# A change to a kernel

A Trainium2 kernel in Tile. Each change is traced through the code before it is run; then its result is given, and at the end why.

## The inputs

From the reference program:

~~~python
kernel_name = 'mk_decoder_postln_d1_seqx_r2_0a5fe8'
~~~

The reference program's inputs, by name, type and shape:

~~~text
x: float32 [16, 256, 512]
ctx_1024: float32 [16, 256, 512]
L0_attn_norm_w: float32 [512]
L0_attn_in_proj_w: float32 [2320, 512]
L0_attn_conv_w: float32 [1280, 4]
L0_attn_conv_b: float32 [1280]
L0_attn_dt_bias: float32 [16]
L0_attn_A_log: float32 [16]
L0_attn_D: float32 [16]
L0_attn_ssm_norm_w: float32 [1024]
L0_attn_out_proj_w: float32 [512, 1024]
L0_attn_post_norm_w: float32 [512]
L0_attn_gate_w: float32 [1376, 512]
L0_attn_up_w: float32 [1376, 512]
L0_attn_down_w: float32 [512, 1376]
L0_xattn_Wq: float32 [512, 512]
L0_xattn_bq: float32 [512]
L0_xattn_Wk: float32 [512, 512]
L0_xattn_bk: float32 [512]
L0_xattn_Wv: float32 [512, 512]
L0_xattn_bv: float32 [512]
L0_xattn_Wo: float32 [512, 512]
L0_xattn_bo: float32 [512]
L0_ffn_w1: float32 [2048, 512]
L0_ffn_b1: float32 [2048]
L0_ffn_w2: float32 [512, 2048]
L0_ffn_b2: float32 [512]
~~~

## The kernel

This version passes the check below. Parts that the changes do not touch are left out, as marked.

~~~python
from contextlib import ExitStack
import concourse.bass as bass
import concourse.tile as tile
from concourse import mybir
from concourse.masks import make_identity
from concourse._compat import with_exitstack
F32 = mybir.dt.float32
F16 = mybir.dt.float16
F8 = mybir.dt.float8e4
AF = mybir.ActivationFunctionType
ALU = mybir.AluOpType
AX = mybir.AxisListType
PSUM = bass.MemoryType.PSUM
DRAM = bass.MemoryType.DRAM
D = 512
DI = 1024
NH = 16
E_IN = 2320
INTER = 1376
FT = (INTER + 127) // 128
HF = 2048
WS = 64.0
INV = 1.0 / WS
GRID = 24576.0
A_MIN = -120.0
@with_exitstack
def decoder(ctx: ExitStack, tc: tile.TileContext, T, out, nb=16, dbg=None, parts="ABC"):
    nc = tc.nc
    act = nc.scalar.activation
    vec = nc.vector
    pool = nc.gpsimd
    mm = nc.tensor.matmul
    NT = nb * 256
    const = ctx.enter_context(tc.tile_pool(name="const", bufs=1))
    dram = ctx.enter_context(tc.tile_pool(name="dram", bufs=1, space=DRAM))
    rows = ctx.enter_context(tc.tile_pool(name="drows", bufs=4, space=DRAM))
    ident = const.tile([128, 128], F32, name="ident")
    make_identity(nc, ident)
    tri = const.tile([128, 256], F32, name="tri")
# ... lines 40 to 42 left out
    ones = const.tile([128, 128], F32, name="ones")
    pool.memset(ones, 1.0)
    mhalf = const.tile([128, 4], F32, name="mhalf")
    pool.memset(mhalf, -0.5)
    def bcast(ap, p):
        return bass.AP(tensor=ap.tensor, offset=ap.offset, ap=[[0, p]] + [list(d) for d in ap.ap])
    def vecload(name, cols):
        t = const.tile([128, cols], F32, name=f"v_{name}")
        nc.sync.dma_start(out=t, in_=T[name])
        return t
    def scaled(src, cols, name):
        t = const.tile([128, cols], F32, name=name)
        vec.tensor_scalar(t, src, WS, None, ALU.mult)
        return t
    def split_w(hi, lo, src, k, c0, c1, stage, scale):
        n = min(128, src.shape[0] - k * 128)
        st = stage.tile([128, 1024], F32, name="wst")
        w = c1 - c0
        nc.sync.dma_start(out=st[:n, :w], in_=src[k * 128:k * 128 + n, c0:c1])
        sc = scale if isinstance(scale, float) else scale[:n, k:k + 1]
        act(hi[:n, k, c0:c1], st[:n, :w], AF.Copy, scale=sc)
        vec.scalar_tensor_tensor(lo[:n, k, c0:c1], st[:n, :w], sc, hi[:n, k, c0:c1],
                                 ALU.mult, ALU.subtract)
    def rsqrt(dst, src, n, mul, eps):
        pool.tensor_scalar(dst, src, mul, eps, ALU.mult, ALU.add)
        pool.tensor_tensor(dst, dst, mhalf[:, :n], ALU.pow)
    def mm3(ps, ah, al, bh, bl, first, last):
        mm(ps, ah, bh, start=first, stop=False)
        mm(ps, ah, bl, start=False, stop=False)
        mm(ps, al, bh, start=False, stop=last)
    h1d = dram.tile([NT, D], F32, name="h1d")
    u2d = dram.tile([2, NT, D], F16, name="u2d")
    x1d = dram.tile([NT, D], F32, name="x1d")
    if "A" in parts:
        with ExitStack() as es:
            wp = es.enter_context(tc.tile_pool(name="wA", bufs=1))
            stg = es.enter_context(tc.tile_pool(name="stA", bufs=2))
            wk = es.enter_context(tc.tile_pool(name="wkA", bufs=2))
            sm = es.enter_context(tc.tile_pool(name="smA", bufs=2))
            ps = es.enter_context(tc.tile_pool(name="psA", bufs=2, space=PSUM))
# ... lines 83 to 87 left out
            cws = const.tile([128, 10, 4], F32, name="cws")
# ... lines 89 to 91 left out
            dtb = const.tile([128, 2, NH], F32, name="dtb")
            aexp = const.tile([128, 2, NH], F32, name="aexp")
# ... lines 94 to 96 left out
            aneg = const.tile([128, 2, NH], F32, name="aneg")
# ... lines 98 to 100 left out
            amod = const.tile([128, 2, NH], F32, name="amod")
            vec.tensor_scalar(amod, aneg, -1e30, None, ALU.max)
            gmask = const.tile([128, 384], F32, name="gmask")
            vec.tensor_copy(gmask[:, 0:256], tri)
            vec.tensor_copy(gmask[:, 256:384], tri[:, 0:128])
            wih = wp.tile([128, 4, E_IN], F16, name="wih")
            wil = wp.tile([128, 4, E_IN], F16, name="wil")
            for c0, c1 in ((1024, 2048), (2048, 2320), (0, 1024)):
                for k in range(4):
                    split_w(wih, wil, T["in_proj_wT"], k, c0, c1, stg, nws)
            woh = wp.tile([128, 8, D], F16, name="woh")
            wol = wp.tile([128, 8, D], F16, name="wol")
            for k in range(8):
                split_w(woh, wol, T["out_proj_wT"], k, 0, D, stg, sws)
            for b in range(nb):
                tok = slice(b * 256, b * 256 + 256)
                xb = wk.tile([128, 2, D], F32, name="xb")
                nc.sync.dma_start(out=xb, in_=T["x"][tok].rearrange("(j p) d -> p j d", p=128))
                ss = sm.tile([128, 2], F32, name="ss")
                junk = wk.tile([128, D], F32, name="junk", bufs=1)
                for j in range(2):
                    act(junk, xb[:, j], AF.Square, accum_out=ss[:, j:j + 1])
                r = sm.tile([128, 2], F32, name="r")
                rsqrt(r, ss, 2, 1.0 / D, 1e-6)
                ut = wk.tile([128, 2, 2, D], F16, name="ut", bufs=1)
                uT = wk.tile([128, 2, 4, 256], F16, name="uT")
# ... lines 127 to 133 left out
                uh, ul = uT[:, 0], uT[:, 1]
                pdt = ps.tile([128, 2, NH], F32, name="pdt", tag="sm", bufs=1)
# ... lines 136 to 140 left out
                v = sm.tile([128, 2, NH], F32, name="v")
                vec.scalar_tensor_tensor(v, pdt, INV, dtb, ALU.mult, ALU.add)
                ev = sm.tile([128, 2, NH], F32, name="ev")
                act(ev, v, AF.Abs)
                act(ev, ev, AF.Exp, scale=-1.0)
                uu = sm.tile([128, 2, NH], F32, name="uu")
                vec.tensor_scalar(uu, ev, 1.0, None, ALU.add)
                ln = sm.tile([128, 2, NH], F32, name="ln")
                act(ln, uu, AF.Ln)
                dm = sm.tile([128, 2, NH], F32, name="dm")
                vec.tensor_scalar(dm, uu, -1.0, 1e-30, ALU.add, ALU.max)
                rc = sm.tile([128, 2, NH], F32, name="rc")
# ... lines 153 to 157 left out
                dt = sm.tile([128, 2, NH], F32, name="dt")
                vec.scalar_tensor_tensor(dt, v, 0.0, ln, ALU.max, ALU.add)
                aa = sm.tile([128, 2, 2, NH], F32, name="aa")
                at = sm.tile([128, 2, NH], F32, name="at")
                vec.scalar_tensor_tensor(at, dt, 1.0, aneg, ALU.min, ALU.mult)
                am = sm.tile([128, 2, NH], F32, name="am")
# ... lines 164 to 166 left out
                ag = sm.tile([128, 2, NH], F32, name="ag")
                vec.tensor_scalar(ag, at, GRID, None, ALU.add)
                vec.tensor_scalar(aa[:, :, 0], ag, GRID, None, ALU.subtract)
                vec.tensor_tensor(aa[:, :, 1], at, aa[:, :, 0], ALU.subtract)
                pcs = ps.tile([128, 2, 2 * NH], F32, name="pcs", tag="sm", bufs=1)
                aaf = aa.rearrange("p j s h -> p j (s h)")
                mm(pcs[:, 0], tri[:, 0:128], aaf[:, 0], start=True, stop=True)
                mm(pcs[:, 1], tri[:, 0:128], aaf[:, 1], start=True, stop=False)
                mm(pcs[:, 1], ones, aaf[:, 0], start=False, stop=True)
                nhi = sm.tile([128, 2, NH], F32, name="nhi")
                vec.tensor_scalar(nhi, pcs[:, :, 0:NH], -1.0, None, ALU.mult)
                wsc = sm.tile([128, 2, NH], F32, name="wsc")
                act(wsc, pcs[:, :, NH:2 * NH], AF.Exp, scale=-1.0)
                vec.tensor_tensor(wsc, wsc, dt, ALU.mult)
                prw = ps.tile([2 * NH, 256], F32, name="prw", tag="sm", bufs=1)
                mm(prw, aaf[:, 0], tri, start=True, stop=False)
                mm(prw[:, 128:256], aaf[:, 1], tri[:, 0:128], start=False, stop=True)
                rw = sm.tile([2 * NH, 2, 256], F32, name="rw", bufs=1)
                vec.tensor_copy(rw[:, 0], prw)
                act(rw[:, 1], prw, AF.Exp)
                rd = rows.tile([2 * NH, 256], F32, name="rd")
                nc.sync.dma_start(out=rd[0:NH], in_=rw[0:NH, 0])
                nc.sync.dma_start(out=rd[NH:2 * NH], in_=rw[NH:2 * NH, 1])
                hiBs = []
                for hh in range(4):
                    hiB = wk.tile([128, 4, 256], F32, name="hiB", bufs=5)
                    nc.sync.dma_start(out=hiB, in_=bcast(rd[hh * 4:hh * 4 + 4], 128))
                    hiBs.append(hiB)
                elB = wk.tile([128, 8, 256], F32, name="elB", bufs=1)
                rde = rd[NH:2 * NH].rearrange("(i e) t -> e i t", e=2)
                for e in range(2):
                    nc.sync.dma_start(out=elB[e * 64:e * 64 + 64], in_=bcast(rde[e], 64))
                xcs = []
                bc = wk.tile([128, 2, 256], F32, name="bc")
                for mp in (8, 4, 5, 6, 7):
                    pm = ps.tile([128, 2, 256], F32, name="pm", tag="mm", bufs=3)
                    for q in range(2):
                        m = mp * 2 + q
                        for k in range(4):
                            mm3(pm[:, q], wih[:, k, m * 128:m * 128 + 128],
                                wil[:, k, m * 128:m * 128 + 128], uh[:, k], ul[:, k],
                                k == 0, k == 3)
                    acc = wk.tile([128, 2, 256], F32, name="acc")
                    for q in range(2):
                        c = mp * 2 + q - 8
                        act(acc[:, q], pm[:, q], AF.Identity, scale=cws[:, c, 3:4], bias=cb[:, c:c + 1])
                        for s in range(1, 4):
                            vec.scalar_tensor_tensor(acc[:, q, s:], pm[:, q, :256 - s],
                                                     cws[:, c, 3 - s:4 - s], acc[:, q, s:],
                                                     ALU.mult, ALU.add)
                    if mp == 8:
                        dst = bc
                    else:
                        dst = wk.tile([128, 2, 256], F32, name="xc", bufs=5)
                        xcs.append(dst)
                    act(dst, acc, AF.Silu)
                szs = []
                for mp in range(4):
                    pm = ps.tile([128, 2, 256], F32, name="pm", tag="mm", bufs=3)
                    for q in range(2):
                        m = mp * 2 + q
                        for k in range(4):
                            mm3(pm[:, q], wih[:, k, m * 128:m * 128 + 128],
                                wil[:, k, m * 128:m * 128 + 128], uh[:, k], ul[:, k],
                                k == 0, k == 3)
                    sz = wk.tile([128, 2, 256], F32, name="sz", bufs=6)
                    act(sz, pm, AF.Silu, scale=INV)
                    szs.append(sz)
                pg = ps.tile([128, 384], F32, name="pg", tag="t", bufs=2)
                mm(pg[:, 0:256], bc[:, 0, 0:128], bc[:, 1], start=True, stop=True)
                mm(pg[:, 256:384], bc[:, 0, 128:256], bc[:, 1, 128:256], start=True, stop=True)
                gm = wk.tile([128, 384], F32, name="gm", bufs=1)
                vec.tensor_tensor(gm, pg, gmask, ALU.mult)
                xss = []
                for gq in range(2):
                    xs = wk.tile([128, 2, 512], F32, name="xs", bufs=2)
                    xss.append(xs)
                    for j in range(2):
                        pt = ps.tile([128, 4, 128], F32, name="pt", tag="t", bufs=2)
                        for q in range(4):
                            nc.tensor.transpose(pt[:, q], xcs[gq * 2 + q // 2][:, q % 2, j * 128:j * 128 + 128], ident)
                        w = wsc[:, j, gq * 8:gq * 8 + 8].unsqueeze(2).broadcast_to([128, 8, 64])
                        vec.tensor_tensor(
                            xs[:, j].rearrange("p (h d) -> p h d", d=64),
                            pt.rearrange("p a (h d) -> p (a h) d", d=64), w, ALU.mult)
                gTs = []
                sq = wk.tile([128, 2, 256], F32, name="sq", bufs=1)
                for i2 in range(4):
                    py = ps.tile([128, 2, 256], F32, name="py", tag="y", bufs=2)
                    hiB = hiBs[i2]
                    for q in range(2):
                        ee = wk.tile([128, 2, 384], F32, name="ee", bufs=4)
                        for e in range(2):
                            h = i2 * 4 + q * 2 + e
                            for j in range(2):
                                tj = slice(j * 128, j * 128 + 128)
                                pool.tensor_scalar(ee[:, e, j * 256:j * 256 + 128], hiB[:, q * 2 + e, tj],
                                                   nhi[:, j, h:h + 1], 0.0, ALU.add, ALU.min)
                            act(ee[:, e, 128:256], hiB[:, q * 2 + e, 128:256], AF.Exp,
                                bias=nhi[:, 0, h:h + 1])
                        ed = ee.rearrange("p e (j t) -> p e j t", t=128)[:, :, 0:3:2]
                        act(ed, ed, AF.Exp)
                        vec.tensor_tensor(ee, ee, gm.unsqueeze(1).broadcast_to([128, 2, 384]), ALU.mult)
                        for e in range(2):
                            h = i2 * 4 + q * 2 + e
                            pp = slice(e * 64, e * 64 + 64)
                            hc = slice((h % 8) * 64, (h % 8) * 64 + 64)
                            mm(py[pp, q], xss[h // 8][:, 0, hc], ee[:, e, 0:256], start=True, stop=False)
                            mm(py[pp, q, 128:256], xss[h // 8][:, 1, hc], ee[:, e, 256:384],
                               start=False, stop=True)
                    t1 = wk.tile([128, 2, 256], F32, name="t1")
                    vec.tensor_tensor(t1, py, elB[:, i2 * 2:i2 * 2 + 2], ALU.mult)
                    for q in range(2):
                        i = i2 * 2 + q
                        vec.scalar_tensor_tensor(t1[:, q], xcs[i2][:, q], dsk[:, i:i + 1], t1[:, q],
                                                 ALU.mult, ALU.add)
                    g = wk.tile([128, 2, 256], F32, name="g")
                    vec.scalar_tensor_tensor(g.rearrange("p a t -> p (a t)"),
                                             t1.rearrange("p a t -> p (a t)"), WS,
                                             szs[i2].rearrange("p a t -> p (a t)"),
                                             ALU.mult, ALU.mult)
                    gT = wk.tile([128, 2, 2, 256], F16, name="gT", bufs=6)
                    gTs.append(gT)
                    gh = gT[:, 0]
                    act(gh, g, AF.Copy)
                    vec.tensor_tensor(gT[:, 1], g, gh, ALU.subtract)
                    if i2 == 0:
                        pool.tensor_tensor(sq, g, g, ALU.mult)
                    else:
                        g2 = wk.tile([128, 2, 256], F32, name="g2", bufs=1)
                        pool.tensor_tensor(g2, g, g, ALU.mult)
                        pool.tensor_tensor(sq, sq, g2, ALU.add)
                pss = ps.tile([128, 2], F32, name="pss", tag="sm", bufs=1)
# ... lines 300 to 303 left out
                ssg = sm.tile([128, 2], F32, name="ssg")
                vec.tensor_copy(ssg, pss)
                rg = sm.tile([128, 2], F32, name="rg")
                rsqrt(rg, ssg, 2, 1.0 / (DI * WS * WS), 1e-6)
                pool.tensor_scalar(rg, rg, INV * INV, None, ALU.mult)
                h1 = wk.tile([128, 2, D], F32, name="h1", bufs=1)
                ss2 = sm.tile([128, 2], F32, name="ss2")
                for j in range(2):
                    tj = slice(j * 128, j * 128 + 128)
                    po = ps.tile([128, D], F32, name="po", tag="mm", bufs=3)
                    for k in range(8):
                        mm3(po, gTs[k // 2][:, 0, k % 2, tj], gTs[k // 2][:, 1, k % 2, tj], woh[:, k], wol[:, k], k == 0, k == 7)
                    vec.scalar_tensor_tensor(h1[:, j], po, rg[:, j:j + 1], xb[:, j], ALU.mult, ALU.add)
                    act(junk, h1[:, j], AF.Square, accum_out=ss2[:, j:j + 1])
                nc.sync.dma_start(out=h1d[tok].rearrange("(j p) d -> p j d", p=128), in_=h1)
                r2 = sm.tile([128, 2], F32, name="r2")
                rsqrt(r2, ss2, 2, 1.0 / D, 1e-6)
                u2 = wk.tile([128, 2, 2, D], F16, name="u2", bufs=1)
# ... lines 322 to 327 left out
                if dbg is not None:
                    nc.sync.dma_start(out=dbg["h1"][tok].rearrange("(j p) d -> p j d", p=128), in_=h1)
    NB2 = max(1, nb // 2)
    def layer_norm(sm, dst, src):
        st = sm.tile([128, 6], F32, name="bnst")
        vec.bn_stats(st, src)
        mv = sm.tile([128, 2], F32, name="bnmv")
        vec.bn_aggr(mv, st)
        rs = sm.tile([128, 2], F32, name="lnrs")
        rsqrt(rs[:, 0:1], mv[:, 1:2], 1, 1.0, 1e-5)
        vec.scalar_tensor_tensor(rs[:, 1:2], mv[:, 0:1], -1.0, rs[:, 0:1], ALU.mult, ALU.mult)
        act(dst, src, AF.Identity, scale=rs[:, 0:1], bias=rs[:, 1:2])
    if "M" in parts:
        with ExitStack() as es:
            wp = es.enter_context(tc.tile_pool(name="wM", bufs=1))
            stg = es.enter_context(tc.tile_pool(name="stM", bufs=2))
            wk = es.enter_context(tc.tile_pool(name="wkM", bufs=2))
            sm = es.enter_context(tc.tile_pool(name="smM", bufs=4))
            ps = es.enter_context(tc.tile_pool(name="psM", bufs=2, space=PSUM))
            pw = vecload("post_norm_w", 4)
            pws = scaled(pw, 4, "pws")
            wgh = wp.tile([128, 4, INTER], F16, name="wgh")
            wgl = wp.tile([128, 4, INTER], F16, name="wgl")
            wuh = wp.tile([128, 4, INTER], F16, name="wuh")
            wul = wp.tile([128, 4, INTER], F16, name="wul")
            for c0, c1 in ((0, 688), (688, INTER)):
# ... lines 354 to 356 left out
            wdh = wp.tile([128, FT, D], F16, name="wdh")
            wdl = wp.tile([128, FT, D], F16, name="wdl")
            for k in range(FT):
                split_w(wdh, wdl, T["down_wT"], k, 0, D, stg, WS)
            for b in range(NB2):
                tok = slice(b * 512, b * 512 + 512)
                uT = wk.tile([128, 2, 4, 512], F16, name="uTm")
                for i in range(2):
                    nc.sync.dma_start(out=uT[:, i], in_=u2d[i, tok], transpose=True)
                xb = wk.tile([128, 4, D], F32, name="xbm")
                hb = wk.tile([128, 4, D], F32, name="hbm")
# ... lines 368 to 371 left out
                hT = wk.tile([128, 2, FT, 512], F16, name="hT")
                for m in range(FT):
                    n = min(128, INTER - m * 128)
                    mc = slice(m * 128, m * 128 + n)
                    pgt = ps.tile([128, 512], F32, name="pgt", tag="g", bufs=3)
                    pup = ps.tile([128, 512], F32, name="pup", tag="u", bufs=3)
# ... lines 378 to 380 left out
                    sg = wk.tile([128, 512], F32, name="sg")
                    act(sg[:n], pgt[:n], AF.Silu, scale=INV)
                    hh = wk.tile([128, 512], F32, name="hh")
# ... lines 384 to 386 left out
                for j in range(4):
                    tj = slice(j * 128, j * 128 + 128)
                    pd = ps.tile([128, D], F32, name="pd", tag="d", bufs=2)
# ... lines 390 to 397 left out
    if "C" in parts:
        src1 = T["x1in"] if "x1in" in T else x1d
        with ExitStack() as es:
            wp = es.enter_context(tc.tile_pool(name="wC", bufs=1))
            stg = es.enter_context(tc.tile_pool(name="stC", bufs=2))
            wk = es.enter_context(tc.tile_pool(name="wkC", bufs=1))
            sm = es.enter_context(tc.tile_pool(name="smC", bufs=4))
            ps = es.enter_context(tc.tile_pool(name="psC", bufs=1, space=PSUM))
            qd = es.enter_context(tc.tile_pool(name="qd", bufs=2, space=DRAM))
            SC = float(1.0 / (32.0 ** 0.5))
            W = {}
            for nme in ("Wk", "Wv", "Wq", "Wo"):
                hi = wp.tile([128, 4, D], F16, name=nme + "h")
                lo = wp.tile([128, 4, D], F16, name=nme + "l")
# ... lines 412 to 414 left out
            w1h = wp.tile([128, 4, HF], F16, name="w1h")
            w1l = wp.tile([128, 4, HF], F16, name="w1l")
            for c0 in (0, 1024):
                for k in range(4):
                    split_w(w1h, w1l, T["w1T"], k, c0, c0 + 1024, stg, WS)
            w2q = wp.tile([128, 16, D], F8, name="w2q")
            for k in range(16):
                st = stg.tile([128, 1024], F32, name="wst")
# ... lines 423 to 428 left out
            bvb = wp.tile([128, D], F32, name="bvb")
            nc.sync.dma_start(out=bvb, in_=bcast(T["bv"], 128))
            bob = wp.tile([128, D], F32, name="bob")
            nc.sync.dma_start(out=bob, in_=bcast(T["bo"], 128))
            b2b = wp.tile([128, D], F32, name="b2b")
            nc.sync.dma_start(out=b2b, in_=bcast(T["b2"], 128))
            b2q = wp.tile([128, D], F16, name="b2q")
            vec.tensor_copy(b2q, b2b, saturate=False)
            NST = 2
            qst = [wp.tile([98, NH, 256], F16, name=f"qst{i}") for i in range(NST)]
            kst = [wp.tile([98, NH, 256], F16, name=f"kst{i}") for i in range(NST)]
            for i in range(NST):
                pool.memset(kst[i][96:98], 1.0)
            def split_T(src, hi_lo, xT, j):
                vec.tensor_copy(hi_lo[:, 0], src)
                pool.tensor_tensor(hi_lo[:, 1], src, hi_lo[:, 0], ALU.subtract)
                for i in range(2):
                    nc.sync.dma_start(out=xT[:, i, :, j * 128:j * 128 + 128], in_=hi_lo[:, i], transpose=True)
            for b in range(NB2):
                tok = slice(b * 512, b * 512 + 512)
                x1 = wk.tile([128, 4, D], F32, name="x1", bufs=1)
                nc.sync.dma_start(out=x1, in_=src1[tok].rearrange("(j p) d -> p j d", p=128))
                cT = wk.tile([128, 2, 4, 512], F16, name="cT")
                for k in range(4):
                    cf = wk.tile([128, 512], F32, name="cf", bufs=2)
# ... lines 454 to 456 left out
                xT = wk.tile([128, 2, 4, 512], F16, name="xT", tag="xT")
                for j in range(4):
                    hl = wk.tile([128, 2, D], F16, name="hl", bufs=2)
                    split_T(x1[:, j], hl, xT, j)
                kd = qd.tile([2, D, 512], F16, name="kd")
                qqd = qd.tile([2, D, 512], F16, name="qqd")
                for nme, aT, bia, sc, dd in (("Wk", cT, bks, INV, kd), ("Wq", xT, bqs, SC * INV, qqd)):
                    wh, wl = W[nme]
                    for m in range(4):
                        pp = ps.tile([128, 512], F32, name="pp", tag="mm", bufs=2)
# ... lines 467 to 469 left out
                        qf = wk.tile([128, 512], F32, name="qf", bufs=2)
                        vec.tensor_scalar(qf, pp, sc, bia[:, m:m + 1], ALU.mult, ALU.add)
                        qh = wk.tile([128, 2, 512], F16, name="qh", bufs=2)
# ... lines 473 to 475 left out
                vv = wk.tile([128, 4, D], F32, name="vv")
                for j in range(4):
                    tj = slice(j * 128, j * 128 + 128)
                    pp = ps.tile([128, 512], F32, name="pp", tag="mm", bufs=2)
# ... lines 480 to 482 left out
                aT = wk.tile([128, 2, 4, 512], F16, name="aT")
                for s in range(2):
# ... lines 485 to 491 left out
                    mx = sm.tile([128, 2, NH], F32, name="mx", bufs=2)
                    nm = sm.tile([128, 2, NH], F32, name="nm", bufs=2)
                    su = sm.tile([128, 2, NH], F32, name="su", bufs=2)
                    pnm = ps.tile([NH, 256], F32, name="pnm", tag="av", bufs=2)
                    for j in range(2):
                        tj = slice(j * 128, j * 128 + 128)
                        for h4 in range(4):
                            sc4 = ps.tile([128, 4, 256], F32, name="sc4", tag="sc", bufs=2)
# ... lines 500 to 504 left out
                            for h in range(4):
                                hh = h4 * 4 + h
                                jk = wk.tile([128, 256], F16, name="jk", bufs=2)
# ... lines 508 to 512 left out
                    nr = sm.tile([NH, 2, 256], F16, name="nr", bufs=2)
                    act(nr[:, 0], pnm, AF.Copy)
                    vec.tensor_tensor(nr[:, 1], pnm, nr[:, 0], ALU.subtract)
                    nrd = rows.tile([2, NH, 256], F16, name="nrd")
                    nc.sync.dma_start(out=nrd.rearrange("i h t -> h i t"), in_=nr)
                    nc.sync.dma_start(out=qs[96:98], in_=nrd)
                    for h4 in range(4):
                        pa = ps.tile([128, 256], F32, name="pa", tag="av", bufs=2)
                        for j in range(2):
                            tj = slice(j * 128, j * 128 + 128)
                            st4 = ps.tile([128, 4, 256], F32, name="st4", tag="sc", bufs=2)
                            for h in range(4):
                                mm(st4[:, h], ks[:, h4 * 4 + h, tj], qs[:, h4 * 4 + h], start=True, stop=True)
                            pT = wk.tile([128, 4, 256], F32, name="pT", bufs=3)
# ... lines 527 to 532 left out
                xT2 = wk.tile([128, 2, 4, 512], F16, name="xT2", tag="xT")
                for j in range(4):
                    tj = slice(j * 128, j * 128 + 128)
                    pool.tensor_tensor(x1[:, j], x1[:, j], bob, ALU.add)
                    pp = ps.tile([128, 512], F32, name="pp", tag="mm", bufs=2)
# ... lines 538 to 541 left out
                    hl = wk.tile([128, 2, D], F16, name="hl", bufs=2)
# ... lines 543 to 545 left out
                hq = wk.tile([128, 16, 512], F8, name="hq")
                for m in range(16):
                    pp = ps.tile([128, 512], F32, name="pp", tag="mm", bufs=2)
# ... lines 549 to 552 left out
                for j in range(4):
                    tj = slice(j * 128, j * 128 + 128)
                    pp = ps.tile([128, 512], F32, name="pp", tag="mm", bufs=2)
                    for k in range(16):
                        mm(pp, hq[:, k, tj], w2q[:, k], start=(k == 0), stop=(k == 15))
                    oq = wk.tile([128, D], F16, name="oq", bufs=2)
# ... lines 559 to 566 left out
    def col(a, n):
        return f(a.reshape(n, 128).T)
# ... lines 569 to 596 left out
def kernel(**inputs):
# ... lines 598 to 602 left out
    T = {}
    for name, a in arrays.items():
        T[name] = nc.dram_tensor(name, a.shape, mybir.dt.from_np(a.dtype), kind="ExternalInput").ap()
    out = nc.dram_tensor("out", (4096, D), F32, kind="ExternalOutput").ap()
    with tile.TileContext(nc) as tc:
        decoder(tc, T, out, parts="AMC")
# ... lines 609 to 611 left out
~~~

## The check

Each version is built for the chip and then run in the instruction-level simulator with its race detector on. The run must end, and the outputs must be finite and agree with the reference within bounds. A version can fail by a data race, a semaphore race, a deadlock, NaN or inf, wrong values, a read of memory that it has not written, or a refusal by the build. The simulator fills memory that was never written with NaN and refuses most reads of bytes that still belong to an earlier tile. Tile gives a tile its slot at its first write; tiles of one tag take their slots in the order in which the code first writes them, while other ready work may be reordered; a deadlock over slots is found when the kernel is built.

## Change 1, to the kernel above

~~~diff
--- before.py
+++ after.py
@@ -1,4 +1,4 @@
-from contextlib import ExitStack
+from contextlib import ExitStack, nullcontext
 import concourse.bass as bass
 import concourse.tile as tile
 from concourse import mybir
@@ -56,7 +56,7 @@
         return t
     def split_w(hi, lo, src, k, c0, c1, stage, scale):
         n = min(128, src.shape[0] - k * 128)
-        st = stage.tile([128, 1024], F32, name="wst")
+        st = stage.tile([128, 512], F32, name="wst")
         w = c1 - c0
         nc.sync.dma_start(out=st[:n, :w], in_=src[k * 128:k * 128 + n, c0:c1])
         sc = scale if isinstance(scale, float) else scale[:n, k:k + 1]
@@ -103,16 +103,24 @@
             gmask = const.tile([128, 384], F32, name="gmask")
             vec.tensor_copy(gmask[:, 0:256], tri)
             vec.tensor_copy(gmask[:, 256:384], tri[:, 0:128])
+            lnd = const.tile([128, 1], F32, name="lnd")
+            pool.memset(lnd, 1.0)
+            dsk64 = scaled(dsk, 8, "dsk64")
             wih = wp.tile([128, 4, E_IN], F16, name="wih")
             wil = wp.tile([128, 4, E_IN], F16, name="wil")
-            for c0, c1 in ((1024, 2048), (2048, 2320), (0, 1024)):
-                for k in range(4):
-                    split_w(wih, wil, T["in_proj_wT"], k, c0, c1, stg, nws)
             woh = wp.tile([128, 8, D], F16, name="woh")
             wol = wp.tile([128, 8, D], F16, name="wol")
-            for k in range(8):
-                split_w(woh, wol, T["out_proj_wT"], k, 0, D, stg, sws)
-            for b in range(nb):
+            def weights_in():
+                for c0, c1 in ((2048, 2320), (1024, 1536), (0, 512), (1536, 2048), (512, 1024)):
+                    for k in range(4):
+                        split_w(wih, wil, T["in_proj_wT"], k, c0, c1, stg, nws)
+                for k in range(8):
+                    split_w(woh, wol, T["out_proj_wT"], k, 0, D, stg, sws)
+            S = [dict() for _ in range(nb)]
+            last = {"silu": None, "exp": None}
+            def after(key):
+                return tc.issue_after(last[key].ins) if last[key] is not None else nullcontext()
+            def norm(b):
                 tok = slice(b * 256, b * 256 + 256)
                 xb = wk.tile([128, 2, D], F32, name="xb")
                 nc.sync.dma_start(out=xb, in_=T["x"][tok].rearrange("(j p) d -> p j d", p=128))
@@ -123,7 +131,7 @@
                 r = sm.tile([128, 2], F32, name="r")
                 rsqrt(r, ss, 2, 1.0 / D, 1e-6)
                 ut = wk.tile([128, 2, 2, D], F16, name="ut", bufs=1)
-                uT = wk.tile([128, 2, 4, 256], F16, name="uT")
+                uT = wk.tile([128, 2, 4, 256], F16, name="uT", bufs=3)
                 for j in range(2):
                     act(ut[:, 0, j], xb[:, j], AF.Copy, scale=r[:, j:j + 1])
                     vec.scalar_tensor_tensor(ut[:, 1, j], xb[:, j], r[:, j:j + 1], ut[:, 0, j],
@@ -131,7 +139,9 @@
                     for i in range(2):
                         nc.sync.dma_start(out=uT[:, i, :, j * 128:j * 128 + 128], in_=ut[:, i, j],
                                           transpose=True)
-                uh, ul = uT[:, 0], uT[:, 1]
+                S[b]["u"] = (uT[:, 0], uT[:, 1])
+            def steps1(b):
+                uh, ul = S[b]["u"]
                 pdt = ps.tile([128, 2, NH], F32, name="pdt", tag="sm", bufs=1)
                 for j in range(2):
                     tj = slice(j * 128, j * 128 + 128)
@@ -142,11 +152,13 @@
                 vec.scalar_tensor_tensor(v, pdt, INV, dtb, ALU.mult, ALU.add)
                 ev = sm.tile([128, 2, NH], F32, name="ev")
                 act(ev, v, AF.Abs)
-                act(ev, ev, AF.Exp, scale=-1.0)
+                ln = sm.tile([128, 2, NH], F32, name="ln")
                 uu = sm.tile([128, 2, NH], F32, name="uu")
-                vec.tensor_scalar(uu, ev, 1.0, None, ALU.add)
-                ln = sm.tile([128, 2, NH], F32, name="ln")
-                act(ln, uu, AF.Ln)
+                with after("silu"):
+                    act(lnd, lnd, AF.Ln)
+                    act(ev, ev, AF.Exp, scale=-1.0)
+                    vec.tensor_scalar(uu, ev, 1.0, None, ALU.add)
+                    act(ln, uu, AF.Ln)
                 dm = sm.tile([128, 2, NH], F32, name="dm")
                 vec.tensor_scalar(dm, uu, -1.0, 1e-30, ALU.add, ALU.max)
                 rc = sm.tile([128, 2, NH], F32, name="rc")
@@ -157,7 +169,7 @@
                 vec.tensor_tensor(ln, ln, dm, ALU.add)
                 dt = sm.tile([128, 2, NH], F32, name="dt")
                 vec.scalar_tensor_tensor(dt, v, 0.0, ln, ALU.max, ALU.add)
-                aa = sm.tile([128, 2, 2, NH], F32, name="aa")
+                aa = sm.tile([128, 2, 2 * NH], F32, name="aa")
                 at = sm.tile([128, 2, NH], F32, name="at")
                 vec.scalar_tensor_tensor(at, dt, 1.0, aneg, ALU.min, ALU.mult)
                 am = sm.tile([128, 2, NH], F32, name="am")
@@ -166,136 +178,153 @@
                 vec.tensor_scalar(at, at, A_MIN, None, ALU.max)
                 ag = sm.tile([128, 2, NH], F32, name="ag")
                 vec.tensor_scalar(ag, at, GRID, None, ALU.add)
-                vec.tensor_scalar(aa[:, :, 0], ag, GRID, None, ALU.subtract)
-                vec.tensor_tensor(aa[:, :, 1], at, aa[:, :, 0], ALU.subtract)
+                vec.tensor_scalar(aa[:, :, 0:NH], ag, GRID, None, ALU.subtract)
+                vec.tensor_tensor(aa[:, :, NH:2 * NH], at, aa[:, :, 0:NH], ALU.subtract)
+                S[b]["aa"], S[b]["dt"] = aa, dt
+            def steps2(b):
+                aa, dt = S[b]["aa"], S[b]["dt"]
                 pcs = ps.tile([128, 2, 2 * NH], F32, name="pcs", tag="sm", bufs=1)
-                aaf = aa.rearrange("p j s h -> p j (s h)")
-                mm(pcs[:, 0], tri[:, 0:128], aaf[:, 0], start=True, stop=True)
-                mm(pcs[:, 1], tri[:, 0:128], aaf[:, 1], start=True, stop=False)
-                mm(pcs[:, 1], ones, aaf[:, 0], start=False, stop=True)
+                mm(pcs[:, 0], tri[:, 0:128], aa[:, 0], start=True, stop=True)
+                mm(pcs[:, 1], tri[:, 0:128], aa[:, 1], start=True, stop=False)
+                mm(pcs[:, 1], ones, aa[:, 0], start=False, stop=True)
                 nhi = sm.tile([128, 2, NH], F32, name="nhi")
                 vec.tensor_scalar(nhi, pcs[:, :, 0:NH], -1.0, None, ALU.mult)
                 wsc = sm.tile([128, 2, NH], F32, name="wsc")
-                act(wsc, pcs[:, :, NH:2 * NH], AF.Exp, scale=-1.0)
-                vec.tensor_tensor(wsc, wsc, dt, ALU.mult)
+                with after("silu"):
+                    act(wsc, pcs[:, :, NH:2 * NH], AF.Exp, scale=-1.0)
+                vec.scalar_tensor_tensor(wsc, wsc, WS, dt, ALU.mult, ALU.mult)
                 prw = ps.tile([2 * NH, 256], F32, name="prw", tag="sm", bufs=1)
-                mm(prw, aaf[:, 0], tri, start=True, stop=False)
-                mm(prw[:, 128:256], aaf[:, 1], tri[:, 0:128], start=False, stop=True)
+                mm(prw, aa[:, 0], tri, start=True, stop=False)
+                mm(prw[:, 128:256], aa[:, 1], tri[:, 0:128], start=False, stop=True)
                 rw = sm.tile([2 * NH, 2, 256], F32, name="rw", bufs=1)
                 vec.tensor_copy(rw[:, 0], prw)
-                act(rw[:, 1], prw, AF.Exp)
+                with after("silu"):
+                    last["exp"] = act(rw[:, 1], prw, AF.Exp)
                 rd = rows.tile([2 * NH, 256], F32, name="rd")
                 nc.sync.dma_start(out=rd[0:NH], in_=rw[0:NH, 0])
                 nc.sync.dma_start(out=rd[NH:2 * NH], in_=rw[NH:2 * NH, 1])
-                hiBs = []
-                for hh in range(4):
-                    hiB = wk.tile([128, 4, 256], F32, name="hiB", bufs=5)
-                    nc.sync.dma_start(out=hiB, in_=bcast(rd[hh * 4:hh * 4 + 4], 128))
-                    hiBs.append(hiB)
-                elB = wk.tile([128, 8, 256], F32, name="elB", bufs=1)
-                rde = rd[NH:2 * NH].rearrange("(i e) t -> e i t", e=2)
+                S[b]["rd"], S[b]["nhi"], S[b]["wsc"] = rd, nhi, wsc
+                S[b]["hiB"], S[b]["elB"] = [], []
+                for g in range(4):
+                    hiB = wk.tile([128, 4, 256], F32, name="hiB", bufs=4)
+                    nc.sync.dma_start(out=hiB, in_=bcast(rd[g * 4:g * 4 + 4], 128))
+                    S[b]["hiB"].append(hiB)
+            def decay(b):
+                nhi = S[b]["nhi"]
+                S[b]["ee"] = []
+                for g in range(4):
+                    hiB = S[b]["hiB"][g]
+                    for q in range(2):
+                        ee = wk.tile([128, 2, 384], F32, name="ee", bufs=8)
+                        for e in range(2):
+                            h = g * 4 + q * 2 + e
+                            for j in range(2):
+                                tj = slice(j * 128, j * 128 + 128)
+                                vec.tensor_scalar(ee[:, e, j * 256:j * 256 + 128], hiB[:, q * 2 + e, tj],
+                                                  nhi[:, j, h:h + 1], 0.0, ALU.add, ALU.min)
+                            with after("silu"):
+                                act(ee[:, e, 128:256], hiB[:, q * 2 + e, 128:256], AF.Exp,
+                                    bias=nhi[:, 0, h:h + 1])
+                        ed = ee.rearrange("p e (j t) -> p e j t", t=128)[:, :, 0:3:2]
+                        with after("silu"):
+                            last["exp"] = act(ed, ed, AF.Exp)
+                        S[b]["ee"].append(ee)
+            def project(b, mp):
+                uh, ul = S[b]["u"]
+                pm = ps.tile([128, 2, 256], F32, name="pm", tag="mm", bufs=4)
+                for q in range(2):
+                    m = mp * 2 + q
+                    for k in range(4):
+                        mm3(pm[:, q], wih[:, k, m * 128:m * 128 + 128],
+                            wil[:, k, m * 128:m * 128 + 128], uh[:, k], ul[:, k], k == 0, k == 3)
+                return pm
+            def conv(b, mp, dst):
+                pm = project(b, mp)
+                acc = wk.tile([128, 2, 256], F32, name="acc", bufs=3)
+                for q in range(2):
+                    c = mp * 2 + q - 8
+                    act(acc[:, q], pm[:, q], AF.Identity, scale=cws[:, c, 3:4], bias=cb[:, c:c + 1])
+                    for s in range(1, 4):
+                        vec.scalar_tensor_tensor(acc[:, q, s:], pm[:, q, :256 - s],
+                                                 cws[:, c, 3 - s:4 - s], acc[:, q, s:],
+                                                 ALU.mult, ALU.add)
+                with after("exp"):
+                    last["silu"] = act(dst, acc, AF.Silu)
+            def mixing(b):
+                bc = wk.tile([128, 2, 256], F32, name="bc")
+                conv(b, 8, bc)
+                pg = ps.tile([128, 384], F32, name="pg", tag="t", bufs=1)
+                mm(pg[:, 0:256], bc[:, 0, 0:128], bc[:, 1], start=True, stop=True)
+                mm(pg[:, 256:384], bc[:, 0, 128:256], bc[:, 1, 128:256], start=True, stop=True)
+                gm = wk.tile([128, 384], F32, name="gm")
+                vec.tensor_tensor(gm, pg, gmask, ALU.mult)
+                S[b]["gm"] = gm
+            def group_in(b, g):
+                xc = wk.tile([128, 2, 256], F32, name="xc", bufs=3)
+                conv(b, 4 + g, xc)
+                pm = project(b, g)
+                sz = wk.tile([128, 2, 256], F32, name="sz", bufs=2)
+                with after("exp"):
+                    last["silu"] = act(sz, pm, AF.Silu, scale=INV)
+                elB = wk.tile([128, 2, 256], F32, name="elB", bufs=2)
+                rde = S[b]["rd"][NH + g * 4:NH + g * 4 + 4].rearrange("(i e) t -> e i t", e=2)
                 for e in range(2):
                     nc.sync.dma_start(out=elB[e * 64:e * 64 + 64], in_=bcast(rde[e], 64))
-                xcs = []
-                bc = wk.tile([128, 2, 256], F32, name="bc")
-                for mp in (8, 4, 5, 6, 7):
-                    pm = ps.tile([128, 2, 256], F32, name="pm", tag="mm", bufs=3)
+                esz = wk.tile([128, 2, 256], F32, name="esz", bufs=2)
+                pool.tensor_tensor(esz, sz, elB, ALU.mult)
+                xdz = wk.tile([128, 2, 256], F32, name="xdz", bufs=2)
+                pool.tensor_tensor(xdz, sz, xc, ALU.mult)
+                S[b][g] = (xc, esz, xdz)
+            def group_out(b, g):
+                xc, esz, xdz = S[b][g]
+                wsc, gm = S[b]["wsc"], S[b]["gm"]
+                pt = ps.tile([128, 2, 2, 128], F32, name="pt", tag="t", bufs=1)
+                for j in range(2):
                     for q in range(2):
-                        m = mp * 2 + q
-                        for k in range(4):
-                            mm3(pm[:, q], wih[:, k, m * 128:m * 128 + 128],
-                                wil[:, k, m * 128:m * 128 + 128], uh[:, k], ul[:, k],
-                                k == 0, k == 3)
-                    acc = wk.tile([128, 2, 256], F32, name="acc")
-                    for q in range(2):
-                        c = mp * 2 + q - 8
-                        act(acc[:, q], pm[:, q], AF.Identity, scale=cws[:, c, 3:4], bias=cb[:, c:c + 1])
-                        for s in range(1, 4):
-                            vec.scalar_tensor_tensor(acc[:, q, s:], pm[:, q, :256 - s],
-                                                     cws[:, c, 3 - s:4 - s], acc[:, q, s:],
-                                                     ALU.mult, ALU.add)
-                    if mp == 8:
-                        dst = bc
-                    else:
-                        dst = wk.tile([128, 2, 256], F32, name="xc", bufs=5)
-                        xcs.append(dst)
-                    act(dst, acc, AF.Silu)
-                szs = []
-                for mp in range(4):
-                    pm = ps.tile([128, 2, 256], F32, name="pm", tag="mm", bufs=3)
-                    for q in range(2):
-                        m = mp * 2 + q
-                        for k in range(4):
-                            mm3(pm[:, q], wih[:, k, m * 128:m * 128 + 128],
-                                wil[:, k, m * 128:m * 128 + 128], uh[:, k], ul[:, k],
-                                k == 0, k == 3)
-                    sz = wk.tile([128, 2, 256], F32, name="sz", bufs=6)
-                    act(sz, pm, AF.Silu, scale=INV)
-                    szs.append(sz)
-                pg = ps.tile([128, 384], F32, name="pg", tag="t", bufs=2)
-                mm(pg[:, 0:256], bc[:, 0, 0:128], bc[:, 1], start=True, stop=True)
-                mm(pg[:, 256:384], bc[:, 0, 128:256], bc[:, 1, 128:256], start=True, stop=True)
-                gm = wk.tile([128, 384], F32, name="gm", bufs=1)
-                vec.tensor_tensor(gm, pg, gmask, ALU.mult)
-                xss = []
-                for gq in range(2):
-                    xs = wk.tile([128, 2, 512], F32, name="xs", bufs=2)
-                    xss.append(xs)
+                        nc.tensor.transpose(pt[:, j, q], xc[:, q, j * 128:j * 128 + 128], ident)
+                xs = wk.tile([128, 2, 4, 64], F32, name="xs")
+                w = wsc[:, :, g * 4:g * 4 + 4].unsqueeze(3).broadcast_to([128, 2, 4, 64])
+                vec.tensor_tensor(xs, pt.rearrange("p j q (e d) -> p j (q e) d", d=64), w, ALU.mult)
+                py = ps.tile([128, 2, 256], F32, name="py", tag="y", bufs=2)
+                for q in range(2):
+                    ee = S[b]["ee"][g * 2 + q]
+                    vec.tensor_tensor(ee, ee, gm.unsqueeze(1).broadcast_to([128, 2, 384]), ALU.mult)
+                    for e in range(2):
+                        pp = slice(e * 64, e * 64 + 64)
+                        mm(py[pp, q], xs[:, 0, q * 2 + e], ee[:, e, 0:256], start=True, stop=False)
+                        mm(py[pp, q, 128:256], xs[:, 1, q * 2 + e], ee[:, e, 256:384], start=False, stop=True)
+                tt = wk.tile([128, 2, 256], F32, name="tt")
+                vec.tensor_tensor(tt, py, esz, ALU.mult)
+                for q in range(2):
+                    i = g * 2 + q
+                    vec.scalar_tensor_tensor(tt[:, q], xdz[:, q], dsk64[:, i:i + 1], tt[:, q],
+                                             ALU.mult, ALU.add)
+                gT = wk.tile([128, 2, 2, 256], F16, name="gT", bufs=5)
+                act(gT[:, 0], tt, AF.Copy)
+                pool.tensor_tensor(gT[:, 1], tt, gT[:, 0], ALU.subtract)
+                if g == 0:
+                    sq = wk.tile([128, 2, 256], F32, name="sq")
+                    S[b]["sq"], S[b]["gT"] = sq, []
+                    pool.tensor_tensor(sq, tt, tt, ALU.mult)
+                else:
+                    sq = S[b]["sq"]
+                    g2 = wk.tile([128, 2, 256], F32, name="g2", bufs=1)
+                    pool.tensor_tensor(g2, tt, tt, ALU.mult)
+                    pool.tensor_tensor(sq, sq, g2, ALU.add)
+                S[b]["gT"].append(gT)
+            def finish(b):
+                tok = slice(b * 256, b * 256 + 256)
+                sq, gTs = S[b]["sq"], S[b]["gT"]
+                pos = []
+                for j in range(2):
+                    po = ps.tile([128, D], F32, name="po", tag="mm", bufs=4)
+                    pos.append(po)
+                for k0, k1 in ((0, 6), (6, 8)):
                     for j in range(2):
-                        pt = ps.tile([128, 4, 128], F32, name="pt", tag="t", bufs=2)
-                        for q in range(4):
-                            nc.tensor.transpose(pt[:, q], xcs[gq * 2 + q // 2][:, q % 2, j * 128:j * 128 + 128], ident)
-                        w = wsc[:, j, gq * 8:gq * 8 + 8].unsqueeze(2).broadcast_to([128, 8, 64])
-                        vec.tensor_tensor(
-                            xs[:, j].rearrange("p (h d) -> p h d", d=64),
-                            pt.rearrange("p a (h d) -> p (a h) d", d=64), w, ALU.mult)
-                gTs = []
-                sq = wk.tile([128, 2, 256], F32, name="sq", bufs=1)
-                for i2 in range(4):
-                    py = ps.tile([128, 2, 256], F32, name="py", tag="y", bufs=2)
-                    hiB = hiBs[i2]
-                    for q in range(2):
-                        ee = wk.tile([128, 2, 384], F32, name="ee", bufs=4)
-                        for e in range(2):
-                            h = i2 * 4 + q * 2 + e
-                            for j in range(2):
-                                tj = slice(j * 128, j * 128 + 128)
-                                pool.tensor_scalar(ee[:, e, j * 256:j * 256 + 128], hiB[:, q * 2 + e, tj],
-                                                   nhi[:, j, h:h + 1], 0.0, ALU.add, ALU.min)
-                            act(ee[:, e, 128:256], hiB[:, q * 2 + e, 128:256], AF.Exp,
-                                bias=nhi[:, 0, h:h + 1])
-                        ed = ee.rearrange("p e (j t) -> p e j t", t=128)[:, :, 0:3:2]
-                        act(ed, ed, AF.Exp)
-                        vec.tensor_tensor(ee, ee, gm.unsqueeze(1).broadcast_to([128, 2, 384]), ALU.mult)
-                        for e in range(2):
-                            h = i2 * 4 + q * 2 + e
-                            pp = slice(e * 64, e * 64 + 64)
-                            hc = slice((h % 8) * 64, (h % 8) * 64 + 64)
-                            mm(py[pp, q], xss[h // 8][:, 0, hc], ee[:, e, 0:256], start=True, stop=False)
-                            mm(py[pp, q, 128:256], xss[h // 8][:, 1, hc], ee[:, e, 256:384],
-                               start=False, stop=True)
-                    t1 = wk.tile([128, 2, 256], F32, name="t1")
-                    vec.tensor_tensor(t1, py, elB[:, i2 * 2:i2 * 2 + 2], ALU.mult)
-                    for q in range(2):
-                        i = i2 * 2 + q
-                        vec.scalar_tensor_tensor(t1[:, q], xcs[i2][:, q], dsk[:, i:i + 1], t1[:, q],
-                                                 ALU.mult, ALU.add)
-                    g = wk.tile([128, 2, 256], F32, name="g")
-                    vec.scalar_tensor_tensor(g.rearrange("p a t -> p (a t)"),
-                                             t1.rearrange("p a t -> p (a t)"), WS,
-                                             szs[i2].rearrange("p a t -> p (a t)"),
-                                             ALU.mult, ALU.mult)
-                    gT = wk.tile([128, 2, 2, 256], F16, name="gT", bufs=6)
-                    gTs.append(gT)
-                    gh = gT[:, 0]
-                    act(gh, g, AF.Copy)
-                    vec.tensor_tensor(gT[:, 1], g, gh, ALU.subtract)
-                    if i2 == 0:
-                        pool.tensor_tensor(sq, g, g, ALU.mult)
-                    else:
-                        g2 = wk.tile([128, 2, 256], F32, name="g2", bufs=1)
-                        pool.tensor_tensor(g2, g, g, ALU.mult)
-                        pool.tensor_tensor(sq, sq, g2, ALU.add)
+                        tj = slice(j * 128, j * 128 + 128)
+                        for k in range(k0, k1):
+                            mm3(pos[j], gTs[k // 2][:, 0, k % 2, tj], gTs[k // 2][:, 1, k % 2, tj],
+                                woh[:, k], wol[:, k], k == 0, k == 7)
                 pss = ps.tile([128, 2], F32, name="pss", tag="sm", bufs=1)
                 for j in range(2):
                     for q in range(2):
@@ -306,14 +335,13 @@
                 rg = sm.tile([128, 2], F32, name="rg")
                 rsqrt(rg, ssg, 2, 1.0 / (DI * WS * WS), 1e-6)
                 pool.tensor_scalar(rg, rg, INV * INV, None, ALU.mult)
+                xr = wk.tile([128, 2, D], F32, name="xr", bufs=1)
+                nc.sync.dma_start(out=xr, in_=T["x"][tok].rearrange("(j p) d -> p j d", p=128))
                 h1 = wk.tile([128, 2, D], F32, name="h1", bufs=1)
                 ss2 = sm.tile([128, 2], F32, name="ss2")
-                for j in range(2):
-                    tj = slice(j * 128, j * 128 + 128)
-                    po = ps.tile([128, D], F32, name="po", tag="mm", bufs=3)
-                    for k in range(8):
-                        mm3(po, gTs[k // 2][:, 0, k % 2, tj], gTs[k // 2][:, 1, k % 2, tj], woh[:, k], wol[:, k], k == 0, k == 7)
-                    vec.scalar_tensor_tensor(h1[:, j], po, rg[:, j:j + 1], xb[:, j], ALU.mult, ALU.add)
+                junk = wk.tile([128, D], F32, name="junk2", bufs=1)
+                for j in range(2):
+                    vec.scalar_tensor_tensor(h1[:, j], pos[j], rg[:, j:j + 1], xr[:, j], ALU.mult, ALU.add)
                     act(junk, h1[:, j], AF.Square, accum_out=ss2[:, j:j + 1])
                 nc.sync.dma_start(out=h1d[tok].rearrange("(j p) d -> p j d", p=128), in_=h1)
                 r2 = sm.tile([128, 2], F32, name="r2")
@@ -325,8 +353,30 @@
                                              ALU.mult, ALU.subtract)
                 for i in range(2):
                     nc.sync.dma_start(out=u2d[i, tok].rearrange("(j p) d -> p j d", p=128), in_=u2[:, i])
-                if dbg is not None:
+                if dbg is not None and "h1" in dbg:
                     nc.sync.dma_start(out=dbg["h1"][tok].rearrange("(j p) d -> p j d", p=128), in_=h1)
+            norm(0)
+            if nb > 1:
+                norm(1)
+            weights_in()
+            steps1(0)
+            steps2(0)
+            for b in range(nb):
+                if b + 2 < nb:
+                    norm(b + 2)
+                if b + 1 < nb:
+                    steps1(b + 1)
+                decay(b)
+                if b + 1 < nb:
+                    steps2(b + 1)
+                mixing(b)
+                for g in range(4):
+                    group_in(b, g)
+                    if g > 0:
+                        group_out(b, g - 1)
+                group_out(b, 3)
+                finish(b)
+                S[b] = None
     NB2 = max(1, nb // 2)
     def layer_norm(sm, dst, src):
         st = sm.tile([128, 6], F32, name="bnst")
@@ -350,7 +400,7 @@
             wgl = wp.tile([128, 4, INTER], F16, name="wgl")
             wuh = wp.tile([128, 4, INTER], F16, name="wuh")
             wul = wp.tile([128, 4, INTER], F16, name="wul")
-            for c0, c1 in ((0, 688), (688, INTER)):
+            for c0, c1 in ((0, 512), (512, 1024), (1024, INTER)):
                 for k in range(4):
                     split_w(wgh, wgl, T["gate_wT"], k, c0, c1, stg, pws)
                     split_w(wuh, wul, T["up_wT"], k, c0, c1, stg, pws)
@@ -414,12 +464,12 @@
                 W[nme] = (hi, lo)
             w1h = wp.tile([128, 4, HF], F16, name="w1h")
             w1l = wp.tile([128, 4, HF], F16, name="w1l")
-            for c0 in (0, 1024):
+            for c0 in range(0, HF, 512):
                 for k in range(4):
-                    split_w(w1h, w1l, T["w1T"], k, c0, c0 + 1024, stg, WS)
+                    split_w(w1h, w1l, T["w1T"], k, c0, c0 + 512, stg, WS)
             w2q = wp.tile([128, 16, D], F8, name="w2q")
             for k in range(16):
-                st = stg.tile([128, 1024], F32, name="wst")
+                st = stg.tile([128, 512], F32, name="wst")
                 nc.sync.dma_start(out=st[:, :D], in_=T["w2T"][k * 128:k * 128 + 128])
                 vec.tensor_copy(w2q[:, k], st[:, :D], saturate=False)
             bqs = vecload("bq", 4)
~~~

### Trace

1. The hunks, in order:
   - `nullcontext` is imported.
   - The staging tile `wst` shrinks from 1024 to 512 columns; all column splits in A, M and C change with it.
   - New const tiles `lnd` [128,1], set to 1.0, and `dsk64` appear.
   - Weight loading becomes `weights_in`. The batch loop becomes `norm`, `steps1`, `steps2`, `decay`, `mixing`, `group_in`, `group_out`, `finish`, software-pipelined through `S[b]` and `last`.
   - `uT` goes to 3 slots, `hiB` to 4, `ee` to 8; new tags are `esz`, `xdz`, `tt`, `xr`, `junk2`.
   - PSUM becomes `mm` 4 (was 3) and `t` 1 (was 2).
   - The factor WS moves into `wsc` and `dsk64`.
   - `tc.issue_after` orders ScalarE work by table set.

2. Does any chunk overflow 512 staging columns? The input chunks are 272, 512, 512, 512, 512 and cover 0..2320. M has 512, 512, 352. C walks `range(0, HF, 512)`, four chunks. The `woh` and `w2q` copies use D = 512. The unseen Wk/Wv/Wq/Wo calls are not guessed at. The printed ones fit.

3. PSUM: `sm` 1 + `mm` 4 + `t` 1 + `y` 2 = 8 banks, and eight exist. `pt` is 2·2·128·4 = 2048 bytes, one bank. `finish` opens two `po` tiles, which lie in separate banks, so the k==0 start of one cannot clear bits of the other. In `py`, the q=1 start clears its quadrants' bits after both q=0 matmuls of that half are done, and q=0 gets no further accumulation.

4. SBUF in phase A, in bytes per partition. `wp` is 37120 + 16384 = 53504 and staging 2·2048 = 4096.
   `wk`: xb 8192, junk 2048, ut 4096, uT 12288, hiB 16384, ee 24576, acc 6144, bc 4096, gm 3072, xc 6144, sz 4096, elB 4096, esz 4096, xdz 4096, xs 4096, tt 4096, gT 10240, sq 4096, g2 2048, xr 4096, h1 4096, junk2 2048, u2 4096, in all 142336.
   These three total 199936. The const tiles come to about 4.7 KB and `sm` to about 6 KB (rw 2048, aa 512, a dozen 128-byte tiles doubled). The sum is near 210.7 KB against about 212,800, so it fits by about 2 KB. The old three came to 198400, so the growth is 1536 plus the two small const tiles.

5. Do slots cycle? `norm(b+2)` needs a third `uT` while b and b+1 live: 3 slots. `hiB`: `decay(b)` reads precede the four writes of `steps2(b+1)`. `ee`: eight tiles of b are released by `group_out(b,3)` before `decay(b+1)`. Group order is in0, in1, out0, in2, out1, in3, out2, out3, so `esz`/`xdz` of g=2 take the slots out0 freed. `gT`: four live, and the second of b+1 waits for `finish(b)`, which needs no `gT` of b+1. `wsc` and `nhi` hold b and b+1 in two slots. In tag `sm` the order is pdt(b+1), pcs(b+1), prw(b+1), pss(b); pss waits only for the prw readers. No cycle is found.

6. Can `issue_after` close a cycle? In `steps2(b+1)`, `last["silu"]` is the silu of `group_in(b-1,3)`, traced earlier. In `mixing(b)`, `last["exp"]` is the rw exponential of `steps2(b+1)`, which needs `uT(b+1)` and `aa(b+1)`, all traced earlier too. At b=0 the first `steps1` and `steps2` get `nullcontext`. Every edge points backwards in code order.

7. Arithmetic: `wsc` carries WS, so `py` does. `tt = py * esz` gives WS·y·el·silu(z), and `dsk64 * xdz` adds WS·D·x·silu(z). That equals the old `g`. Head index: `xs[:, j, q*2+e]` with `wsc[:, :, g*4:g*4+4]` is head 4g+2q+e, matching `ee` index g*2+q. `elB` slices rows NH+4g..+4 and splits them as (i e). `rg` still divides WS out twice over. The `aa` layout [128,2,32] equals the old flattened one.

8. Engine legality: the GpSimd operations on `esz`, `xdz`, `sq` and `gT[:, 1]` touch only SBUF. The `xs` multiply has one PSUM input, and three free dimensions beside the partition, within the three-dimensional patterns. `xr` is reloaded from `T["x"]` before `h1` reads it, and `junk2` is written only as a discard.

9. The new table primer: `pool.memset(lnd, 1.0)` stands once, outside `steps1`, while `act(lnd, lnd, AF.Ln)` stands inside it. Is the value stable under repetition? `steps1(0)`: ln(1) = 0 is written back to `lnd`. `steps1(1)`, called in the loop trip b=0: ln(0) = -inf is written to all 128 partitions. `steps1(2)`: ln(-inf) = NaN. From there to `steps1(15)` it stays NaN. No line restores 1.0, and `lnd` is a single const slot.

10. Does that reach an output? No printed line reads `lnd` except the primer itself, so the final tensors do not carry it. The non-finite value nevertheless arises in an executed ScalarE instruction. The Trainium skill says special inputs give per-function constants and shows no clamp for Ln that would avoid it. The check counts finiteness; a non-finite intermediate falls under NaN or inf on the way. If only outputs were examined, the primer would be harmless.

11. Do the neighbouring exponentials add infinities? `ev` is Exp of −|v|, at most 1. The diagonal `ee` is clamped at 0 by `ALU.min`. The off-diagonal block uses the same bias as before. `uu` lies in [1,2], so the real Ln is finite. Only the primer is unbounded.

12. Weighing: slots, banks, space, indices and scaling close. The one fault is certain on every schedule: the second execution of the in-place Ln gives -inf and the third NaN, because each depends on the previous write of the same tile. The forecast is a stop over a non-finite value in `lnd` at the second `steps1`; the remaining doubt is whether a dead scratch value is examined.

Verdict before the run: it produces NaN or inf (chance of passing: 27 in 100).

### Result

The version produced NaN or inf.

~~~text
NonfiniteError: dt.float32@lnd_123_set:[[1, 128], [1, 1]]_acted has 128 nan elements, 100%
~~~

## Trying a fix

Step 9 found this fault: the 128 NaN elements in `lnd` are its third Ln, where the message names the [128, 1] tile whole. A repair can keep the primer's input at 1.0 on every call; the const tile `ones`, which no printed line rewrites, supplies that.

~~~diff
--- before.py
+++ after.py
@@ -156,5 +156,5 @@
                 uu = sm.tile([128, 2, NH], F32, name="uu")
                 with after("silu"):
-                    act(lnd, lnd, AF.Ln)
+                    act(lnd, ones[:, 0:1], AF.Ln)
                     act(ev, ev, AF.Exp, scale=-1.0)
                     vec.tensor_scalar(uu, ev, 1.0, None, ALU.add)
~~~

Each primer now computes ln(1) = 0 from a constant, so no call feeds the next, and the Ln still stands inside the `after("silu")` block. No tile, slot or byte is added, and `lnd` is only overwritten. The build already accepted slots and space. The remaining doubt is a fault in later stages, such as `finish` or phases M and C, that the early stop hid; steps 5 to 7 hold there. Chance of passing: 87 in 100.

The patched version passed the check.

The run confirms that a primer fed by the constant `ones[:, 0:1]` ends the NaN, and that nothing hidden behind it fails the check; the patched version was not run on a chip. The patch cures the fault and gives up no overlap; `pool.memset(lnd, 1.0)` is now dead. A separate output tile would also do. "steps 5 to 7 hold there" is false for phases M and C: those steps trace phase A. That the NaN elements "are its third Ln" is inferred from step 9, since the message gives no call.

## Why change 1 failed

The rule comes from the message: the checker refuses NaN in the result of an executed ScalarE activation, although no output uses it. An activation that is repeated per batch and feeds on its own last result must therefore stay finite under that repetition, which Ln from 1.0 does not. Before the change there was no primer, and the one printed Ln of phase A, `act(ln, uu, AF.Ln)`, read a `uu` computed afresh in each batch.

On a chip (not run) only the checker objects: `lnd` is a new name and nothing but this instruction reads it, so no output carries the value. The Trainium skill's page on ScalarE says zeros, infinities and NaN give per-function constants.

The trace in hindsight. Step 9 decided it.

False in step 6: "`last["exp"]` is the rw exponential of `steps2(b+1)`". With nb=16, trip b=15 skips `steps2`, so it is the last `act(ed, ed, AF.Exp)` of `decay(15)`. Also, "`last["silu"]` is the silu of `group_in(b-1,3)`" holds only from b=1: in trip b=0 it is still None, so `steps2(1)` gets no edge. The edges still point backwards.

Step 12's "at the second `steps1`" is unsettled: the message gives no call.

The sums of step 4 recount: 142336, 199936 and 198400. Its const and `sm` totals rest partly on left-out lines and estimates.

The result settles the doubt in steps 10 and 12: a dead scratch value is examined. The patched version, which differs only in the primer's input, shows that the build accepts the slots and space of steps 2 to 5, and that the order and scaling of steps 6 and 7 pass in the simulator.

To carry over. When a dummy activation is added to preload a table set and runs once per loop trip, check whether its output overwrites its input; if it does, iterate the function by hand for a few trips. An activation's result that nothing reads still counts.
